# A change to a kernel

A Trainium2 kernel in raw Bass. Each change is traced through the code before it is run; then its result is given, and at the end why.

## The inputs

From the reference program:

~~~python
kernel_name = 'mk_adj_preln_d2_adj_r2_321b0d'
_drawn_inputs = setup_inputs
def setup_inputs(seed: int=0):
    np.random.seed(seed)
    _w = jnp.asarray
    def _rec_inputs():
        import jax
        import jax.numpy as jnp
        _gk = jax.random.key(seed)
        x = -0.0002928 + 1 * jax.random.normal(jax.random.fold_in(_gk, 1), (8, 1024, 128), jnp.float32)
        _a = jax.random.bernoulli(jax.random.fold_in(_gk, 2), 0.015625, (8, 1024, 1024))
        adj = _a.astype(jnp.int32)
        return (x, adj)
    x, adj = _rec_inputs()
    def _L0_gnn_setup():
        import jax, jax.numpy as jnp
        import numpy as np
        IN_F = 128
        OUT_F = 128
        ALPHA = 0.2
        def _xavier(key, shape, gain=1.414):
            fan_in, fan_out = (shape[0], shape[1])
            limit = gain * np.sqrt(6.0 / (fan_in + fan_out))
            return jax.random.uniform(key, shape, jnp.float32, -limit, limit)
        key = jax.random.key(seed)
        k1, k2, k3, k4 = jax.random.split(key, 4)
        B, N = (8, 1024)
        h = jax.random.normal(k1, (B, N, IN_F), jnp.float32)
        adj = jax.random.randint(k2, (B, N, N), 0, 2, jnp.int32)
        W = _xavier(k3, (IN_F, OUT_F))
        a = _xavier(k4, (2 * OUT_F, 1))
        return {'h': h, 'adj': adj, 'W': W, 'a': a}
    _L0_gnn_all = _L0_gnn_setup()
    _L0_gnn_in = {k: v for k, v in _L0_gnn_all.items() if k in ('W', 'a')}
    del _L0_gnn_all
    def _L1_gnn_setup():
        import jax, jax.numpy as jnp
        import numpy as np
        NEG_INF = -1000000000.0
        LEAKY_SLOPE = 0.2
        key = jax.random.key(seed)
        k1, k2, k3, k4 = jax.random.split(key, 4)
        B, N, D_in, D_out = (8, 1024, 128, 128)
        x = jax.random.normal(k1, (B, N, D_in), dtype=jnp.float32)
        adj_matrix = jax.random.randint(k2, (B, N, N), 0, 2, dtype=jnp.int32)
        W = jax.random.normal(k3, (D_out, D_in), dtype=jnp.float32) / np.sqrt(D_in)
        a = jax.random.normal(k4, (1, 2 * D_out), dtype=jnp.float32) / np.sqrt(2 * D_out)
        return {'x': x, 'adj_matrix': adj_matrix, 'W': W, 'a': a}
    _L1_gnn_all = _L1_gnn_setup()
    _L1_gnn_in = {k: v for k, v in _L1_gnn_all.items() if k in ('W', 'a')}
    del _L1_gnn_all
    return {'x': x, 'adj': adj, 'L0_gnn_W': _L0_gnn_in['W'], 'L0_gnn_a': _L0_gnn_in['a'], 'L1_gnn_W': _L1_gnn_in['W'], 'L1_gnn_a': _L1_gnn_in['a']}
def setup_inputs(seed=0):
    import zlib
    import numpy as np
    out = dict(_drawn_inputs(seed))
    spreads = {}
    factors = {}
    for name, (base, spread) in spreads.items():
        noise = np.random.default_rng([zlib.crc32(name.encode()), seed]).standard_normal(out[name].shape)
        drawn = base * np.exp(spread * noise) if base else spread * noise
        out[name] = jnp.asarray(drawn.astype(out[name].dtype))
    for name, factor in factors.items():
        out[name] = (out[name] * factor).astype(out[name].dtype)
    return out
~~~

## The kernel

This version passes the check below.

~~~python
from contextlib import ExitStack
import concourse.bass as bass
from concourse import mybir
P = 128
F32 = mybir.dt.float32
I32 = mybir.dt.int32
ALU = mybir.AluOpType
ACT = mybir.ActivationFunctionType
AX_X = mybir.AxisListType.X
SLOPE = 0.2
EPS = 1e-5
EMPTY = 2.0 ** -112
Q_SCALE = 2.0 ** 80
def gat_two_layers(nc, x, adj, w0, w0t, a0, w1, w1t, a1, r_rows, out):
    B, T, _, N = adj.shape
    D = x.shape[2]
    C = D + 1
    E = D + 2
    BANK = 512
    NB = 3
    LAST = 2 * B - 1
    SLOTS = 3
    TAKE_AFTER = 3
    LAST_SPLIT = T // 2
    DVE_SHARE = 5
    WARM = (8, 2, 2, 8, 10)
    NORM_LATE = (1, LAST - 2)
    bank_of = [(i // NB, i % NB) for i in range(T)]
    tiles_in = [NB, NB, T - 2 * NB]
    xv = x.rearrange("b (p t) d -> b p (t d)", t=T)
    ov = out.rearrange("b (p t) d -> b p (t d)", t=T)
    with ExitStack() as ctx:
        def sb(name, shape, dt=F32):
            return ctx.enter_context(nc.sbuf_tensor(name, shape, dt))
        def ps(name, shape):
            return ctx.enter_context(nc.psum_tensor(name, shape, F32))
        def sem(name):
            return ctx.enter_context(nc.semaphore(name))
        ident = sb("ident", [P, P])
        neg_half = sb("neg_half", [P, T])
        gate = sb("gate", [P, 1])
        rT = sb("rT", [T, P])
        act_gate = sb("act_gate", [P, 1])
        w_ext = sb("w_ext", [P, 2, E])
        w_tr = sb("w_tr", [P, 2, D])
        a_cols = sb("a_cols", [P, 2, 2])
        adj_sb = sb("adj_sb", [P, SLOTS * T * N], I32)
        x0 = sb("x0", [P, SLOTS * T * D])
        x1 = sb("x1", [P, SLOTS * T * D])
        stats = sb("stats", [P, T, 6])
        mean2 = sb("mean2", [P, T])
        mdiff = sb("mdiff", [P, T])
        m2sum = sb("m2sum", [P, T])
        negmean = sb("negmean", [P, T])
        shift = sb("shift", [P, T])
        between = sb("between", [P, T])
        vareps = sb("vareps", [P, T])
        rstd = sb("rstd", [P, T])
        xn = sb("xn", [P, T, D])
        hT = sb("hT", [P, T * P])
        hsum = sb("hsum", [P, 1])
        wh = sb("wh", [P, 2, T, C])
        ecol = sb("ecol", [P, T, 2])
        emax = sb("emax", [P, 1])
        cmax = sb("cmax", [P, 1])
        zrow = sb("zrow", [P, T])
        args = sb("args", [P, 3, T])
        sqr = sb("sqr", [P, 2, 3, T])
        row_r = sb("row_r", [P, 2, N])
        uniform = sb("uniform", [P, 2, C])
        pbuf = sb("pbuf", [P, T, N])
        rec = sb("rec", [P, T])
        hp = sb("hp", [P, T, D])
        ex = sb("ex", [P, T * D])
        acc = ps("acc", [P, NB, BANK])
        prj = ps("prj", [P, NB, BANK])
        tp = ps("tp", [P, 2 * BANK])
        USUM = prj[:, NB - 1, tiles_in[-1] * E:tiles_in[-1] * E + D]
        w_in = sem("w_in")
        x_half = sem("x_half")
        xn_dve = sem("xn_dve")
        row0_dve = sem("row0_dve")
        p_half = sem("p_half")
        x_first = [sem(f"x_first{b}") for b in range(SLOTS)]
        x_in = sem("x_in")
        adj_in = [sem(f"adj_in{t}") for t in range(T)]
        const_set = sem("const_set")
        wa_done = sem("wa_done")
        wext_ready = sem("wext_ready")
        bn_done = sem("bn_done")
        halves_done = sem("halves_done")
        mean_ready = sem("mean_ready")
        vareps_ready = sem("vareps_ready")
        rstd_ready = sem("rstd_ready")
        shift_ready = sem("shift_ready")
        xn_ready = sem("xn_ready")
        tr_done = sem("tr_done")
        hT_ready = sem("hT_ready")
        prj_done = sem("prj_done")
        e_copied = sem("e_copied")
        wh_ready = sem("wh_ready")
        emax_ready = sem("emax_ready")
        emax_spread = sem("emax_spread")
        cmax_ready = sem("cmax_ready")
        z_ready = sem("z_ready")
        args_ready = sem("args_ready")
        sqr_ready = sem("sqr_ready")
        q_ready = sem("q_ready")
        r_spread = sem("r_spread")
        row0_ready = sem("row0_ready")
        r_turned = sem("r_turned")
        rT_ready = sem("rT_ready")
        r_written = sem("r_written")
        row_in = sem("row_in")
        p_ready = sem("p_ready")
        p_used = sem("p_used")
        acc_done = sem("acc_done")
        rec_ready = sem("rec_ready")
        last_ready = sem("last_ready")
        ex_ready = sem("ex_ready")
        elu_ready = sem("elu_ready")
        hp_free = sem("hp_free")
        bits_set = sem("bits_set")
        acc_drained = sem("acc_drained")
        acc_seeded = sem("acc_seeded")
        x1_ready = sem("x1_ready")
        out_stored = sem("out_stored")
        def wait_x(eng, b):
            if isinstance(b, int) and b < SLOTS:
                if b == 0:
                    eng.wait_ge(x_half, 16)
                eng.wait_ge(x_first[b], 16)
            else:
                eng.wait_ge(x_in, 16 * (b - SLOTS + 1))
        def xn_before(m):
            return T * m - DVE_SHARE
        def x_at(buf, b):
            return buf[:, bass.ds((b % SLOTS) * (T * D), T * D)]
        def x3_at(buf, b):
            return x_at(buf, b).rearrange("p (t d) -> p t d", t=T)
        def adj_at(b, t):
            return adj_sb[:, bass.ds((b % SLOTS) * (T * N) + t * N, N)]
        def schedule(eng, stage, setup, last):
            def pair(b):
                stage(2 * b + 3, 1, 1, b, (0, b + 2), 0, (1, b + 1))
                stage(2 * b + 4, 0, 0, b + 3, (1, b), 1, (0, b + 4))
            setup()
            stage(0, 0, 0, 0, None, 0, (0, 2))
            stage(1, 1, 0, 1, (0, 0), 0, (1, 0))
            stage(2, 0, 0, 2, (0, 1), 1, (0, 3))
            pair(0)
            with eng.Fori(1, B - 4) as b:
                pair(b)
            stage(LAST - 4, 1, 1, B - 4, (0, B - 2), 0, (1, B - 3))
            stage(LAST - 3, 0, 0, B - 1, (1, B - 4), 1, (1, B - 2))
            stage(LAST - 2, 1, 1, B - 3, (0, B - 1), 1, (1, B - 1))
            stage(LAST - 1, 0, 1, B - 2, (1, B - 3), 1, None)
            stage(LAST, 1, 1, B - 1, (1, B - 2), None, None)
            last()
        def first(n):
            return isinstance(n, int) and n == 0
        def stage_of_layer1(b):
            return LAST - 1 if isinstance(b, int) and b == B - 2 else 2 * b + 3
        def norm_is_late(n):
            return isinstance(n, int) and n in NORM_LATE
        block = ctx.enter_context(nc.Block())
        @block.sync
        def _(sp):
            def load_adj(b, t):
                sp.dma_start(adj_at(b, t), adj[b, t]).then_inc(adj_in[t], 16)
            def later_x(b):
                sp.wait_ge(x1_ready, b - SLOTS + 1)
                if not isinstance(b, int) or b > SLOTS:
                    sp.wait_ge(x_in, 16 * (b - SLOTS))
                sp.dma_start(x_at(x0, b), xv[b]).then_inc(x_in, 16)
            def next_adj(b, tiles):
                for t in tiles:
                    sp.wait_ge(adj_in[t], 16 * b)
                    load_adj(b, t)
            def later_adj(b, tiles):
                for t in tiles:
                    sp.wait_ge(p_ready, T * (2 * b + 3) + t + 1)
                    load_adj(b + SLOTS, t)
            def write_r(m):
                sp.wait_ge(rT_ready, m)
                sp.dma_start(r_rows, rT[:, :]).then_inc(r_written, 16)
            def spread_row(m, g):
                sp.wait_ge(r_written, 16 * m)
                sp.dma_start(row_r[:, g, :],
                             r_rows.rearrange("t p -> (t p)").partition_broadcast(P)
                             ).then_inc(row_in, 16)
            def load_row(m, g):
                write_r(m)
                spread_row(m, g)
            def store(b):
                sp.wait_ge(hp_free, stage_of_layer1(b) + 1)
                sp.dma_start(ov[b], x_at(x1, b)).then_inc(out_stored, 16)
            half = T * D // 2
            sp.dma_start(x0[:, 0:half], xv[0][:, 0:half]).then_inc(x_half, 16)
            sp.dma_start(x0[:, half:2 * half], xv[0][:, half:2 * half]).then_inc(x_first[0], 16)
            sp.dma_start(x_at(x0, 1), xv[1]).then_inc(x_first[1], 16)
            for l, (w, wt, a) in enumerate(((w0, w0t, a0), (w1, w1t, a1))):
                sp.dma_start(w_tr[:, l, :], wt).then_inc(w_in, 16)
                sp.dma_start(a_cols[:, l, :], a).then_inc(w_in, 16)
                sp.dma_start(w_ext[:, l, 0:D], w).then_inc(w_in, 16)
            sp.dma_start(x_at(x0, 2), xv[2]).then_inc(x_first[2], 16)
            for t in range(T):
                load_adj(0, t)
            next_adj(1, range(4))
            write_r(1)
            next_adj(1, [4])
            spread_row(1, 1)
            next_adj(1, range(5, T))
            next_adj(2, range(5))
            load_row(2, 0)
            next_adj(2, range(5, T))
            later_x(3)
            load_row(3, 1)
            later_x(4)
            def two_stages(b, x_too):
                later_adj(b, range(TAKE_AFTER + 2))
                load_row(2 * b + 4, 0)
                later_adj(b, range(TAKE_AFTER + 2, T))
                if x_too:
                    later_x(b + 5)
                write_r(2 * b + 5)
                store(b)
                spread_row(2 * b + 5, 1)
            with sp.Fori(0, B - 5) as b:
                two_stages(b, True)
            for b in range(B - 5, B - SLOTS):
                two_stages(b, False)
            load_row(LAST - 1, 0)
            store(B - 3)
            load_row(LAST, 1)
            store(B - 2)
            for k in range(NB):
                sp.wait_ge(last_ready, k + 1)
                lo, hi = k * NB * D, (k * NB + tiles_in[k]) * D
                sp.dma_start(ov[B - 1][:, lo:hi],
                             x_at(x1, B - 1)[:, lo:hi]).then_inc(out_stored, 16)
            sp.wait_ge(out_stored, 16 * (B - 1 + NB))
        @block.gpsimd
        def _(pool):
            def normaliser(m):
                pool.wait_ge(vareps_ready, m + 1)
                if not isinstance(m, int) or m > 0:
                    pool.wait_ge(xn_ready, xn_before(m))
                if isinstance(m, int) and m == 1:
                    pool.wait_ge(xn_dve, DVE_SHARE)
                nc.gpsimd.tensor_tensor(rstd[:, :], vareps[:, :], neg_half[:, :],
                                        ALU.pow).then_inc(rstd_ready, 1)
                pool.wait_ge(rstd_ready, m + 1)
                nc.gpsimd.tensor_tensor(shift[:, :], negmean[:, :], rstd[:, :],
                                        ALU.mult).then_inc(shift_ready, 1)
            def setup():
                nc.gpsimd.memset(ident[:, :], 0.0).then_inc(const_set, 1)
                pool.wait_ge(const_set, 1)
                nc.gpsimd.affine_select(out=ident[:, :], in_=ident[:, :],
                                        compare_op=ALU.not_equal, fill=1.0, base=0,
                                        pattern=[[-1, P]], channel_multiplier=1).then_inc(const_set, 1)
                nc.gpsimd.memset(neg_half[:, :], -0.5).then_inc(const_set, 1)
                nc.gpsimd.memset(uniform[:, :, D:C], EMPTY * N).then_inc(const_set, 1)
                pool.wait_ge(const_set, 4)
                normaliser(0)
                normaliser(1)
                normaliser(2)
            def stage(n, g, l, b, epi, prep, norm):
                if norm is not None and not first(n):
                    normaliser(n + 2)
            schedule(pool, stage, setup, lambda: None)
        @block.scalar
        def _(act):
            def normalise(m, l, b):
                if not isinstance(m, int) or m > 0:
                    act.wait_ge(tr_done, m)
                act.wait_ge(shift_ready, m + 1)
                nc.scalar.activation(act_gate[:, :], shift[:, 0:1], ACT.Copy)
                src = x3_at(x1 if l else x0, b)
                for t in range(DVE_SHARE if isinstance(m, int) and m == 0 else 0, T):
                    nc.scalar.activation(xn[:, t, :], src[:, t, :], ACT.Identity,
                                         bias=shift[:, t:t + 1],
                                         scale=rstd[:, t:t + 1]).then_inc(xn_ready, 1)
            def copy_hT(m):
                act.wait_ge(tr_done, m + 1)
                nc.scalar.activation(hT[:, :], tp[:, :], ACT.Relu,
                                     accum_out=hsum[:, :]).then_inc(hT_ready, 1)
            def exps(m, g):
                act.wait_ge(args_ready, m + 1)
                nc.scalar.activation(sqr[:, g, :, :], args[:, :, :], ACT.Exp).then_inc(sqr_ready, 1)
                act.wait_ge(sqr_ready, m + 1)
                nc.scalar.mul(wh[:, g, :, D], sqr[:, g, 1, :], Q_SCALE).then_inc(q_ready, 1)
            def scale_wh(m, g, tiles):
                act.wait_ge(q_ready, m + 1)
                for t in tiles:
                    k, s = bank_of[t]
                    nc.scalar.activation(wh[:, g, t, 0:D], prj[:, k, s * E:s * E + D], ACT.Copy,
                                         scale=wh[:, g, t, D:C]).then_inc(wh_ready, 1)
            def copy_r(m, g):
                if isinstance(m, int) and m == 0:
                    act.wait_ge(r_spread, 1)
                    nc.scalar.activation(row_r[:, g, 0:N // 2], tp[:, 0:N // 2],
                                         ACT.Copy).then_inc(row0_ready, 1)
                else:
                    act.wait_ge(r_turned, m)
                    nc.scalar.activation(rT[:, :], tp[0:T, 0:P], ACT.Copy).then_inc(rT_ready, 1)
            def drain(e, g):
                if not (isinstance(e, int) and e == 0):
                    act.wait_ge(hp_free, e)
                for t, (k, s) in enumerate(bank_of):
                    if s == 0:
                        act.wait_ge(rec_ready, NB * e + k + 1)
                    op = nc.scalar.activation(hp[:, t, :], acc[:, k, s * C:s * C + D], ACT.Copy,
                                              scale=rec[:, t:t + 1])
                    if s == tiles_in[k] - 1:
                        op.then_inc(acc_drained, 1)
                    if k > 0 and s == 0:
                        reseed(e, g, k - 1)
                reseed(e, g, NB - 1)
            def reseed(e, g, k):
                act.wait_ge(acc_drained, NB * e + k + 1)
                seed(g, k)
            def seed(g, k):
                w = tiles_in[k]
                nc.scalar.activation(acc[:, k, 0:w * C].rearrange("p (s c) -> p s c", c=C),
                                     uniform[:, g, :].unsqueeze(1).to_broadcast([P, w, C]),
                                     ACT.Copy).then_inc(acc_seeded, 1)
            def elu_exp(e, b):
                act.wait_ge(acc_drained, NB * e + NB)
                nc.scalar.activation(ex[:, :], hp[:, :, :].rearrange("p t d -> p (t d)"),
                                     ACT.Exp).then_inc(ex_ready, 1)
                act.wait_ge(ex_ready, b + 1)
                nc.scalar.activation(ex[:, :], ex[:, :], ACT.Relu, bias=1.0,
                                     scale=-1.0).then_inc(elu_ready, 1)
            def rows(m, g):
                exps(m, g)
                if isinstance(m, int) and m == 0:
                    scale_wh(m, g, range(2))
                    copy_r(m, g)
                    act.wait_ge(bits_set, 1)
                    act.wait_ge(e_copied, 3)
                    seed(g, 0)
                    scale_wh(m, g, range(2, 4))
                    seed(g, 1)
                    seed(g, 2)
                else:
                    scale_wh(m, g, range(4))
                    copy_r(m, g)
                scale_wh(m, g, range(4, T))
            def setup():
                normalise(0, 0, 0)
                copy_hT(0)
                normalise(1, 0, 1)
                rows(0, 0)
                copy_hT(1)
                normalise(2, 0, 2)
            def stage(n, g, l, b, epi, prep, norm):
                if epi is not None:
                    drain(n - 1, g)
                    if epi[0] == 0:
                        elu_exp(n - 1, epi[1])
                if prep is not None:
                    rows(n + 1, 1 - g)
                if norm is not None:
                    if not first(n):
                        normalise(n + 2, *norm)
                    copy_hT(n + 2)
            schedule(act, stage, setup, lambda: None)
        @block.vector
        def _(dve):
            def statistics(m, l, b):
                if l:
                    dve.wait_ge(x1_ready, b + 1)
                elif isinstance(b, int) and b == 0:
                    dve.wait_ge(x_half, 16)
                else:
                    wait_x(dve, b)
                nc.vector.memset(gate[:, :], 0.0)
                src = x3_at(x1 if l else x0, b)
                for t in range(T):
                    if l == 0 and isinstance(b, int) and b == 0 and t == T // 2:
                        dve.wait_ge(x_first[0], 16)
                    st = nc.vector.bn_stats(stats[:, t, :], src[:, t, :])
                st.then_inc(bn_done, 1)
            def moments(m):
                dve.wait_ge(bn_done, m + 1)
                if not isinstance(m, int) or m > 0:
                    dve.wait_ge(shift_ready, m)
                nc.vector.tensor_tensor(mdiff[:, :], stats[:, :, 1], stats[:, :, 4],
                                        ALU.subtract).then_inc(halves_done, 1)
                nc.vector.scalar_tensor_tensor(m2sum[:, :], stats[:, :, 2], D * EPS, stats[:, :, 5],
                                               ALU.add, ALU.add).then_inc(halves_done, 1)
                nc.vector.tensor_tensor(mean2[:, :], stats[:, :, 1], stats[:, :, 4],
                                        ALU.add).then_inc(halves_done, 1)
                dve.wait_ge(halves_done, 3 * m + 3)
                nc.vector.scalar_tensor_tensor(between[:, :], mdiff[:, :], 0.25, mdiff[:, :],
                                               ALU.mult, ALU.mult).then_inc(mean_ready, 1)
                nc.vector.tensor_scalar(negmean[:, :], mean2[:, :], -0.5, None,
                                        ALU.mult).then_inc(mean_ready, 1)
                dve.wait_ge(mean_ready, 2 * m + 2)
                nc.vector.scalar_tensor_tensor(vareps[:, :], m2sum[:, :], 1.0 / D, between[:, :],
                                               ALU.mult, ALU.add).then_inc(vareps_ready, 1)
            def copy_e(m, g):
                dve.wait_ge(prj_done, m + 1)
                full = prj[:, 0:2, 0:NB * E].rearrange("p b (s e) -> p b s e", e=E)[:, :, :, D:E]
                nc.vector.tensor_copy(ecol[:, 0:2 * NB, :].rearrange("p (b s) e -> p b s e", b=2),
                                      full).then_inc(e_copied, 1)
                part = prj[:, 2, 0:tiles_in[2] * E].rearrange("p (s e) -> p s e", e=E)[:, :, D:E]
                nc.vector.tensor_copy(ecol[:, 2 * NB:T, :], part).then_inc(e_copied, 1)
                nc.vector.tensor_scalar(uniform[:, g, 0:D], USUM, EMPTY, None,
                                        ALU.mult).then_inc(e_copied, 1)
                dve.wait_ge(e_copied, 3 * m + 3)
                nc.vector.tensor_reduce(emax[:, :], ecol[:, :, 1], AX_X, ALU.max).then_inc(emax_ready, 1)
            def exp_args(m):
                dve.wait_ge(emax_spread, m + 1)
                nc.vector.tensor_reduce(cmax[:, :], tp[:, 0:P], AX_X, ALU.max).then_inc(cmax_ready, 1)
                dve.wait_ge(cmax_ready, m + 1)
                nc.vector.tensor_scalar(zrow[:, :], ecol[:, :, 0], cmax[:, 0:1], 0.0, ALU.add,
                                        ALU.max).then_inc(z_ready, 1)
                nc.vector.tensor_scalar(args[:, 0, :], ecol[:, :, 1], cmax[:, 0:1], 1.0 - SLOPE,
                                        ALU.subtract, ALU.mult)
                nc.vector.tensor_scalar(args[:, 1, :], ecol[:, :, 1], cmax[:, 0:1], SLOPE,
                                        ALU.subtract, ALU.mult)
                dve.wait_ge(z_ready, m + 1)
                nc.vector.tensor_scalar(args[:, 2, :], zrow[:, :], SLOPE - 1.0, None,
                                        ALU.mult).then_inc(args_ready, 1)
            def mask(n, g, l, b, t):
                if l == 0:
                    dve.wait_ge(adj_in[t], 16 * (b + 1))
                if not first(n) and t == 0:
                    dve.wait_ge(p_used, n)
                if t == 0:
                    dve.wait_ge(row_in, 16 * n)
                nc.vector.scalar_tensor_tensor(pbuf[:, t, :], row_r[:, g, :],
                                               sqr[:, g, 0, t:t + 1], adj_at(b, t),
                                               ALU.max, ALU.min).then_inc(p_ready, 1)
            def mask_part(g, b, t, cols):
                dve.wait_ge(adj_in[t], 16)
                return nc.vector.scalar_tensor_tensor(pbuf[:, t, cols], row_r[:, g, cols],
                                                      sqr[:, g, 0, t:t + 1],
                                                      adj_at(b, t)[:, cols], ALU.max, ALU.min)
            def invert(e, k):
                dve.wait_ge(acc_done, NB * e + k + 1)
                w = tiles_in[k]
                den = acc[:, k, 0:w * C].rearrange("p (s c) -> p s c", c=C)[:, :, D]
                nc.vector.reciprocal(rec[:, k * NB:k * NB + w], den).then_inc(rec_ready, 1)
            def take_acc(e):
                for k in range(NB):
                    invert(e, k)
            def add_hp(e, l, b):
                hp_row = hp[:, :, :].rearrange("p t d -> p (t d)")
                if l == 0:
                    dve.wait_ge(elu_ready, b + 1)
                    if not isinstance(b, int) or b >= SLOTS:
                        dve.wait_ge(out_stored, 16 * (b - SLOTS + 1))
                    nc.vector.scalar_tensor_tensor(x_at(x1, b), hp_row, 0.0, ex[:, :], ALU.max,
                                                   ALU.subtract).then_inc(hp_free, 1)
                else:
                    dve.wait_ge(acc_drained, NB * e + NB)
                    nc.vector.tensor_tensor(x_at(x1, b), hp_row, x_at(x1, b),
                                            ALU.add).then_inc(hp_free, 1)
            def add_x0(e, l, b):
                if l == 0:
                    dve.wait_ge(hp_free, e + 1)
                    nc.vector.tensor_tensor(x_at(x1, b), x_at(x1, b), x_at(x0, b),
                                            ALU.add).then_inc(x1_ready, 1)
            def setup():
                statistics(0, 0, 0)
                moments(0)
                statistics(1, 0, 1)
                dve.wait_ge(wa_done, 1)
                nc.vector.tensor_copy(w_ext[:, :, D:E],
                                      prj[:, 0, 0:4].rearrange("p (l e) -> p l e", l=2)
                                      ).then_inc(wext_ready, 1)
                dve.wait_ge(shift_ready, 1)
                for t in range(DVE_SHARE):
                    nc.vector.tensor_scalar(xn[:, t, :], x3_at(x0, 0)[:, t, :], rstd[:, t:t + 1],
                                            shift[:, t:t + 1], ALU.mult,
                                            ALU.add).then_inc(xn_dve, 1)
                moments(1)
                statistics(2, 0, 2)
                moments(2)
                copy_e(0, 0)
                exp_args(0)
                dve.wait_ge(r_spread, 2)
                nc.vector.tensor_copy(row_r[:, 0, N // 2:N],
                                      tp[:, N // 2:N]).then_inc(row0_dve, 1)
                dve.wait_ge(row0_ready, 1)
                mask_part(0, 0, 0, slice(0, N // 2)).then_inc(p_half, 1)
                dve.wait_ge(row0_dve, 1)
                mask_part(0, 0, 0, slice(N // 2, N)).then_inc(p_ready, 1)
            def stage(n, g, l, b, epi, prep, norm):
                def masks(*tiles):
                    for t in tiles:
                        mask(n, g, l, b, t)
                def residual(*parts):
                    if epi is not None:
                        for part in parts:
                            part(n - 1, *epi)
                def layernorm():
                    if norm is not None:
                        statistics(n + 2, *norm)
                        moments(n + 2)
                def prep_e():
                    if prep is not None:
                        copy_e(n + 1, 1 - g)
                def prep_args():
                    if prep is not None:
                        exp_args(n + 1)
                if first(n):
                    masks(1, 2)
                    prep_e()
                    masks(3)
                    prep_args()
                    masks(4, 5, 6, 7)
                    return
                if isinstance(n, int) and n == LAST:
                    masks(0, 1)
                    take_acc(n - 1)
                    masks(2, 3, 4)
                    residual(add_hp)
                    masks(5, 6, 7)
                    return
                masks(*range(TAKE_AFTER + 1))
                take_acc(n - 1)
                prep_e()
                masks(4)
                prep_args()
                if norm_is_late(n):
                    residual(add_hp, add_x0)
                    layernorm()
                    masks(5, 6, 7)
                else:
                    layernorm()
                    masks(5)
                    residual(add_hp)
                    masks(6)
                    residual(add_x0)
                    masks(7)
            def last():
                x = x3_at(x1, B - 1)
                for k, w in enumerate(tiles_in):
                    invert(LAST, k)
                    dve.wait_ge(rec_ready, NB * LAST + k + 1)
                    for s in range(w):
                        t = k * NB + s
                        op = nc.vector.scalar_tensor_tensor(x[:, t, :], acc[:, k, s * C:s * C + D],
                                                            rec[:, t:t + 1], x[:, t, :],
                                                            ALU.mult, ALU.add)
                    op.then_inc(last_ready, 1)
            schedule(dve, stage, setup, last)
        @block.tensor
        def _(pe):
            def transposes(m):
                if isinstance(m, int) and m == 1:
                    pe.wait_ge(row0_dve, 1)
                    pe.wait_ge(row0_ready, 1)
                elif not isinstance(m, int) or m > 1:
                    pe.wait_ge(rT_ready, m - 1)
                if not (isinstance(m, int) and m == 0):
                    pe.wait_ge(xn_ready, xn_before(m + 1))
                for t in [*range(DVE_SHARE, T), *range(DVE_SHARE)]:
                    if isinstance(m, int) and m == 0 and t < DVE_SHARE:
                        pe.wait_ge(xn_dve, t + 1)
                    elif isinstance(m, int) and m == 0:
                        pe.wait_ge(xn_ready, t - DVE_SHARE + 1)
                    mm = nc.tensor.transpose(tp[:, t * P:(t + 1) * P], xn[:, t, :], ident[:, :])
                mm.then_inc(tr_done, 1)
            def project(m, l):
                pe.wait_ge(hT_ready, m + 1)
                if not isinstance(m, int) or m > 0:
                    pe.wait_ge(wh_ready, T * m)
                for t, (k, s) in enumerate(bank_of):
                    nc.tensor.matmul(prj[:, k, s * E:(s + 1) * E], hT[:, t * P:(t + 1) * P],
                                     w_ext[:, l, :], start=(s == 0), stop=True,
                                     skip_group_check=True)
                nc.tensor.matmul(USUM, hsum[:, 0:1].to_broadcast([P, P]), w_ext[:, l, 0:D],
                                 start=False, stop=True, skip_group_check=True).then_inc(prj_done, 1)
            def spread_emax(m):
                pe.wait_ge(emax_ready, m + 1)
                nc.tensor.transpose(tp[:, 0:P], emax[:, 0:1].to_broadcast([P, P]),
                                    ident[:, :]).then_inc(emax_spread, 1)
            def spread_r(g):
                pe.wait_ge(sqr_ready, 1)
                for t in range(T):
                    mm = nc.tensor.transpose(tp[:, t * P:(t + 1) * P],
                                             sqr[:, g, 2, t:t + 1].to_broadcast([P, P]), ident[:, :])
                    if t % 4 == 3:
                        mm.then_inc(r_spread, 1)
            def turn_r(m, g):
                pe.wait_ge(sqr_ready, m + 1)
                nc.tensor.transpose(tp[0:T, 0:P], sqr[:, g, 2, :],
                                    ident[:, :]).then_inc(r_turned, 1)
            def set_bits(count):
                for k in ([*range(NB)] * count)[:count]:
                    mm = nc.tensor.matmul(acc[:, k, 0:NB * C], ident[:, :],
                                          ident[:, 0:1].to_broadcast([P, NB * C]), start=True,
                                          stop=True, skip_group_check=True)
                return mm
            def keep_warm(count):
                for _ in range(count):
                    nc.tensor.transpose(tp[:, BANK:BANK + P], ident[:, :], ident[:, :])
            def attend(n, g, t):
                if t % 4 == 0:
                    pe.wait_ge(wh_ready, T * n + t + 4)
                halved = first(n) and t == 0
                if halved:
                    pe.wait_ge(p_half, 1)
                else:
                    pe.wait_ge(p_ready, T * n + t + 1)
                for i, (k, s) in enumerate(bank_of):
                    if halved and i == T // 2:
                        pe.wait_ge(p_ready, 1)
                    if t == 0 and s == 0:
                        pe.wait_ge(acc_seeded, NB * n + k + 1)
                    mm = nc.tensor.matmul(acc[:, k, s * C:(s + 1) * C],
                                          pbuf[:, t, i * P:(i + 1) * P], wh[:, g, t, :],
                                          start=False, stop=(t == T - 1),
                                          skip_group_check=True)
                    if t == T - 1 and s == tiles_in[k] - 1:
                        mm.then_inc(acc_done, 1)
                if t == TAKE_AFTER:
                    mm.then_inc(p_used, 1)
            def attend_last(n, g):
                pe.wait_ge(wh_ready, T * n + T)
                for k, w in enumerate(tiles_in):
                    for t in range(LAST_SPLIT, T):
                        if k == 0:
                            pe.wait_ge(p_ready, T * n + t + 1)
                        for s in range(w):
                            i = k * NB + s
                            mm = nc.tensor.matmul(acc[:, k, s * C:(s + 1) * C],
                                                  pbuf[:, t, i * P:(i + 1) * P], wh[:, g, t, :],
                                                  start=False, stop=(t == T - 1),
                                                  skip_group_check=True)
                    mm.then_inc(acc_done, 1)
            def setup():
                pe.wait_ge(const_set, 4)
                set_bits(WARM[0])
                pe.wait_ge(w_in, 96)
                for l in range(2):
                    mm = nc.tensor.matmul(prj[:, 0, 2 * l:2 * l + 2], w_tr[:, l, :], a_cols[:, l, :],
                                          start=(l == 0), stop=True, skip_group_check=True)
                mm.then_inc(wa_done, 1)
                set_bits(WARM[1])
                transposes(0)
                set_bits(WARM[2]).then_inc(bits_set, 1)
                pe.wait_ge(wext_ready, 1)
                project(0, 0)
                keep_warm(WARM[3])
                spread_emax(0)
                keep_warm(WARM[4])
                spread_r(0)
                transposes(1)
            def stage(n, g, l, b, epi, prep, norm):
                def tiles(*ts):
                    for t in ts:
                        attend(n, g, t)
                if first(n):
                    tiles(0)
                    project(1, prep)
                    tiles(1)
                    spread_emax(1)
                    tiles(2)
                    turn_r(1, 1)
                    tiles(3, 4, 5, 6)
                    transposes(2)
                    tiles(7)
                elif isinstance(n, int) and n == LAST:
                    tiles(*range(LAST_SPLIT))
                    attend_last(n, g)
                else:
                    project(n + 1, prep)
                    tiles(0)
                    spread_emax(n + 1)
                    tiles(1)
                    turn_r(n + 1, 1 - g)
                    tiles(2, 3, 4, 5, 6)
                    if norm is not None:
                        transposes(n + 2)
                    tiles(7)
            schedule(pe, stage, setup, lambda: None)
def kernel(x, adj, L0_gnn_W, L0_gnn_a, L1_gnn_W, L1_gnn_a):
    import numpy as np
    import concourse.bacc as bacc
    from concourse.bass_utils import run_bass_kernel_spmd
    x = np.ascontiguousarray(x)
    b, n, d = x.shape
    t = n // P
    adj = np.asarray(adj).reshape(b, P, t, P, t).transpose(0, 4, 3, 2, 1).reshape(b, t, P, n)
    w0, w1 = np.asarray(L0_gnn_W), np.asarray(L1_gnn_W)
    ins = {
        "x": x, "adj": adj,
        "w0": w0, "w0t": w0.T, "a0": np.asarray(L0_gnn_a).reshape(2, d).T,
        "w1": w1.T, "w1t": w1, "a1": np.asarray(L1_gnn_a).reshape(2, d).T,
    }
    nc = bacc.Bacc("TRN2", target_bir_lowering=False, num_devices=1)
    arrays, aps = {}, []
    for name, a in ins.items():
        a = np.ascontiguousarray(a)
        arrays[f"in_{name}"] = a
        aps.append(nc.dram_tensor(f"in_{name}", a.shape, mybir.dt.from_np(a.dtype),
                                  kind="ExternalInput").ap())
    r_rows = nc.dram_tensor("r_rows", (t, P), F32, kind="Internal").ap()
    res = nc.dram_tensor("out_x", x.shape, F32, kind="ExternalOutput").ap()
    gat_two_layers(nc, *aps, r_rows, res)
    r = run_bass_kernel_spmd(nc, [arrays], core_ids=[0])
    return r.results[0]["out_x"]
~~~

## The check

Each version is built for the chip and then run in the instruction-level simulator with its race detector on. The run must end, and the outputs must be finite and agree with the reference within bounds. A version can fail by a data race, a semaphore race, a deadlock, NaN or inf, wrong values, a read of memory that it has not written, or a refusal by the build. The simulator fills memory that was never written with NaN and refuses most reads of bytes that still belong to an earlier tile.

## Change 1, to the kernel above

~~~diff
--- before.py
+++ after.py
@@ -119,11 +119,12 @@
         last_ready = sem("last_ready")
         ex_ready = sem("ex_ready")
         elu_ready = sem("elu_ready")
-        hp_free = sem("hp_free")
+        hp_read = sem("hp_read")
         bits_set = sem("bits_set")
         acc_drained = sem("acc_drained")
         acc_seeded = sem("acc_seeded")
         x1_ready = sem("x1_ready")
+        out_added = sem("out_added")
         out_stored = sem("out_stored")
         def wait_x(eng, b):
             if isinstance(b, int) and b < SLOTS:
@@ -159,8 +160,18 @@
             last()
         def first(n):
             return isinstance(n, int) and n == 0
-        def stage_of_layer1(b):
-            return LAST - 1 if isinstance(b, int) and b == B - 2 else 2 * b + 3
+        def stage_of_layer0(b):
+            return b if isinstance(b, int) and b < SLOTS else 2 * (b - SLOTS) + 4
+        def epilogues_before(l, b):
+            if l == 0:
+                return b, (max(b - 2, 0) if isinstance(b, int) else b - 2)
+            return (min(b + SLOTS, B) if isinstance(b, int) else b + SLOTS), b
+        def wait_hp(eng, l, b):
+            zeros, ones = epilogues_before(l, b)
+            if not isinstance(zeros, int) or zeros > 0:
+                eng.wait_ge(hp_read, zeros)
+            if not isinstance(ones, int) or ones > 0:
+                eng.wait_ge(out_added, 16 * ones)
         def norm_is_late(n):
             return isinstance(n, int) and n in NORM_LATE
         block = ctx.enter_context(nc.Block())
@@ -169,7 +180,7 @@
             def load_adj(b, t):
                 sp.dma_start(adj_at(b, t), adj[b, t]).then_inc(adj_in[t], 16)
             def later_x(b):
-                sp.wait_ge(x1_ready, b - SLOTS + 1)
+                sp.wait_ge(tr_done, stage_of_layer0(b - SLOTS) + 1)
                 if not isinstance(b, int) or b > SLOTS:
                     sp.wait_ge(x_in, 16 * (b - SLOTS))
                 sp.dma_start(x_at(x0, b), xv[b]).then_inc(x_in, 16)
@@ -193,7 +204,9 @@
                 write_r(m)
                 spread_row(m, g)
             def store(b):
-                sp.wait_ge(hp_free, stage_of_layer1(b) + 1)
+                sp.wait_ge(x1_ready, 16 * (b + 1))
+                if not isinstance(b, int) or b > 0:
+                    sp.wait_ge(out_stored, 16 * b)
                 sp.dma_start(ov[b], x_at(x1, b)).then_inc(out_stored, 16)
             half = T * D // 2
             sp.dma_start(x0[:, 0:half], xv[0][:, 0:half]).then_inc(x_half, 16)
@@ -226,10 +239,8 @@
                 write_r(2 * b + 5)
                 store(b)
                 spread_row(2 * b + 5, 1)
-            with sp.Fori(0, B - 5) as b:
-                two_stages(b, True)
-            for b in range(B - 5, B - SLOTS):
-                two_stages(b, False)
+            for b in range(B - SLOTS):
+                two_stages(b, b < B - 5)
             load_row(LAST - 1, 0)
             store(B - 3)
             load_row(LAST, 1)
@@ -253,6 +264,15 @@
                 pool.wait_ge(rstd_ready, m + 1)
                 nc.gpsimd.tensor_tensor(shift[:, :], negmean[:, :], rstd[:, :],
                                         ALU.mult).then_inc(shift_ready, 1)
+            def residual(e, l, b):
+                if l == 0:
+                    pool.wait_ge(hp_read, b + 1)
+                    pool.dma_start(x_at(x1, b), xv[b], accum_op=ALU.add).then_inc(x1_ready, 16)
+                else:
+                    pool.wait_ge(acc_drained, NB * e + NB)
+                    pool.wait_ge(out_stored, 16 * (b + 1))
+                    pool.dma_start(ov[b], hp[:, :, :].rearrange("p t d -> p (t d)"),
+                                   accum_op=ALU.add).then_inc(out_added, 16)
             def setup():
                 nc.gpsimd.memset(ident[:, :], 0.0).then_inc(const_set, 1)
                 pool.wait_ge(const_set, 1)
@@ -266,9 +286,13 @@
                 normaliser(1)
                 normaliser(2)
             def stage(n, g, l, b, epi, prep, norm):
+                if norm_is_late(n) and epi is not None:
+                    residual(n - 1, *epi)
                 if norm is not None and not first(n):
                     normaliser(n + 2)
-            schedule(pool, stage, setup, lambda: None)
+                if not norm_is_late(n) and epi is not None:
+                    residual(n - 1, *epi)
+            schedule(pool, stage, setup, lambda: pool.wait_ge(out_added, 16 * (B - 1)))
         @block.scalar
         def _(act):
             def normalise(m, l, b):
@@ -304,9 +328,8 @@
                 else:
                     act.wait_ge(r_turned, m)
                     nc.scalar.activation(rT[:, :], tp[0:T, 0:P], ACT.Copy).then_inc(rT_ready, 1)
-            def drain(e, g):
-                if not (isinstance(e, int) and e == 0):
-                    act.wait_ge(hp_free, e)
+            def drain(e, g, l, b):
+                wait_hp(act, l, b)
                 for t, (k, s) in enumerate(bank_of):
                     if s == 0:
                         act.wait_ge(rec_ready, NB * e + k + 1)
@@ -356,7 +379,7 @@
                 normalise(2, 0, 2)
             def stage(n, g, l, b, epi, prep, norm):
                 if epi is not None:
-                    drain(n - 1, g)
+                    drain(n - 1, g, *epi)
                     if epi[0] == 0:
                         elu_exp(n - 1, epi[1])
                 if prep is not None:
@@ -370,7 +393,7 @@
         def _(dve):
             def statistics(m, l, b):
                 if l:
-                    dve.wait_ge(x1_ready, b + 1)
+                    dve.wait_ge(x1_ready, 16 * (b + 1))
                 elif isinstance(b, int) and b == 0:
                     dve.wait_ge(x_half, 16)
                 else:
@@ -447,23 +470,13 @@
             def take_acc(e):
                 for k in range(NB):
                     invert(e, k)
-            def add_hp(e, l, b):
-                hp_row = hp[:, :, :].rearrange("p t d -> p (t d)")
-                if l == 0:
-                    dve.wait_ge(elu_ready, b + 1)
-                    if not isinstance(b, int) or b >= SLOTS:
-                        dve.wait_ge(out_stored, 16 * (b - SLOTS + 1))
-                    nc.vector.scalar_tensor_tensor(x_at(x1, b), hp_row, 0.0, ex[:, :], ALU.max,
-                                                   ALU.subtract).then_inc(hp_free, 1)
-                else:
-                    dve.wait_ge(acc_drained, NB * e + NB)
-                    nc.vector.tensor_tensor(x_at(x1, b), hp_row, x_at(x1, b),
-                                            ALU.add).then_inc(hp_free, 1)
-            def add_x0(e, l, b):
-                if l == 0:
-                    dve.wait_ge(hp_free, e + 1)
-                    nc.vector.tensor_tensor(x_at(x1, b), x_at(x1, b), x_at(x0, b),
-                                            ALU.add).then_inc(x1_ready, 1)
+            def elu(b):
+                dve.wait_ge(elu_ready, b + 1)
+                if not isinstance(b, int) or b >= SLOTS:
+                    dve.wait_ge(out_stored, 16 * (b - SLOTS + 1))
+                nc.vector.scalar_tensor_tensor(x_at(x1, b),
+                                               hp[:, :, :].rearrange("p t d -> p (t d)"), 0.0,
+                                               ex[:, :], ALU.max, ALU.subtract).then_inc(hp_read, 1)
             def setup():
                 statistics(0, 0, 0)
                 moments(0)
@@ -493,10 +506,9 @@
                 def masks(*tiles):
                     for t in tiles:
                         mask(n, g, l, b, t)
-                def residual(*parts):
-                    if epi is not None:
-                        for part in parts:
-                            part(n - 1, *epi)
+                def layer0_end():
+                    if epi is not None and epi[0] == 0:
+                        elu(epi[1])
                 def layernorm():
                     if norm is not None:
                         statistics(n + 2, *norm)
@@ -517,9 +529,7 @@
                 if isinstance(n, int) and n == LAST:
                     masks(0, 1)
                     take_acc(n - 1)
-                    masks(2, 3, 4)
-                    residual(add_hp)
-                    masks(5, 6, 7)
+                    masks(*range(2, T))
                     return
                 masks(*range(TAKE_AFTER + 1))
                 take_acc(n - 1)
@@ -527,16 +537,14 @@
                 masks(4)
                 prep_args()
                 if norm_is_late(n):
-                    residual(add_hp, add_x0)
+                    layer0_end()
                     layernorm()
                     masks(5, 6, 7)
                 else:
                     layernorm()
                     masks(5)
-                    residual(add_hp)
-                    masks(6)
-                    residual(add_x0)
-                    masks(7)
+                    layer0_end()
+                    masks(6, 7)
             def last():
                 x = x3_at(x1, B - 1)
                 for k, w in enumerate(tiles_in):
~~~

### Trace

1. The diff, in order.
 - Semaphores: `hp_free` goes; `hp_read` (+1) and `out_added` (+16) come; `x1_ready` now counts 16 per batch.
 - Helpers `stage_of_layer0`, `epilogues_before`, `wait_hp` replace `stage_of_layer1`.
 - `later_x` waits on `tr_done` rather than `x1_ready`.
 - `store(b)` waits on `x1_ready` and on its own `out_stored`; it now stores layer 0's x1.
 - The sync `Fori` is unrolled.
 - Pool gains `residual`: an accumulating DMA from `xv[b]` into x1 (layer 0), or from `hp` into `ov[b]` (layer 1).
 - `drain` waits through `wait_hp`; Vector loses `add_hp`, `add_x0`, gains `elu`.

2. Stage order fixes the epilogue numbers. With B = 8, LAST = 15: stages 0,1,2 are layer 0 batches 0,1,2; pair(b) gives stage 2b+3 = layer 1 batch b and 2b+4 = layer 0 batch b+3, for b = 0..3; then stage 11 = L1 b4, 12 = L0 b7, 13 = L1 b5, 14 = L1 b6, 15 = L1 b7. `stage_of_layer0`: 0,1,2, then b=3→4, b=7→12. These agree.

3. Does `wait_hp` count right? Epilogue L0 b: preceding zeros b, ones before it: for b=3 (stage 4) only stage 3, one; b-2 = 1. For b=7 (stage 12): L1 0..4, five; b-2 = 5. For b = 0,1,2: zero. L1 b: b=0 (stage 3), zeros 3, ones 0; b=4 (stage 11), zeros 0..6 = 7 = b+3; b=5, zeros 8; b=6, min(9,8)=8. In the loop, `Fori(1, 4)`, symbolic b gives b+3 and b. The epi in pair: stage 2b+3 has epi (0, b+2), which is symbolic for b≥1: zeros b+2, ones b. Batch 3 at b=1 needs ones 1; b = 1. Good. Stage 2b+4 has epi (1, b). Counts agree. Since `hp_read` comes from the Vector read of hp and `out_added` from DMA completion, hp is free when overwritten.

4. `ex`: `elu_exp` writes `ex` while Vector `elu` of the previous layer-0 epilogue reads it. The drain before it waits `hp_read >= b` for that epilogue on the same queue, so every earlier elu has completed. Closed.

5. x1 slot: `elu(b)` writes x1 slot b%3 after `out_stored >= 16*(b-2)` for b≥3. Earlier users of the slot: store of b-3 (waited), statistics and `normalise` of layer 1 batch b-3. For b=3, the elu runs in stage 5 (epi (0,3)), or epilogue of stage 4; normalise of L1 batch 0 is norm 3, done in stage 1. Ordering to Vector: p_used at n=5 depends on attend with projections of hT, which depend on transposes of xn_ready. Closed transitively. The pool accumulate into that slot precedes the store through `x1_ready`. Also closed.
 For numbers, x1 is 3 slots; the store of batch 0 must finish before elu(3).

6. Is the store reachable in time? `store(b)` in `two_stages(b)` follows `write_r(2b+5)` waiting `rT_ready 2b+5`, i.e. `copy_r` of m=2b+5 in stage 2b+4. For b=0: rows(5) in stage 4; stage 4 epi is (1,0), whose drain on Scalar precedes rows(5). That drain needs zeros 3, fine. Pool residual (1,0) needs `out_stored >= 16`, which sync gives after rT_ready 5. Scalar in stage 4: drain, rows(5), normalise(6), copy_hT. Vector in stage 4: no elu. Next drain, stage 5 epi (0,3): waits out_added 16. Pool in stage 4 does normaliser(6) first, then residual; in stage 5 normaliser(7) afterwards. So Pool waits for the store, which waits for rT_ready 5, which is earlier on Scalar. `later_adj(0, ..)` waits p_ready 8*3+t+1, stage 3. `later_x(5)` waits tr_done of stage 4 for batch 2's slot: `stage_of_layer0(2)+1 = 3`, early. No cycle.

7. The tail. Stage 13 is late (NORM_LATE = 1, 13): epi (0,7) first, then normaliser(15). Vector elu(7) waits out_stored 16*5 = 80, the store of batch 4. Sync order: two_stages(0..4) contain stores 0..4; the last, store(4), follows `write_r(13)`, rT_ready 13 from rows(13) in stage 12. Before that, later_adj(4) waits p_ready 8*11+8, stage 11. Fine. Then load_row(14,0): rT_ready 14 comes from rows(14) in Scalar stage 13, after drain(12,…) and elu_exp. The drain for b=7 waits ones=5, `out_added >= 80`: residual (1,4) in stage 12, needing out_stored 80. Closed. Stage 13 Vector: elu, then layernorm with statistics(15) waiting x1_ready 128, from Pool's residual (0,7), issued before normaliser(15). No cycle. rows(14) on Scalar precedes normalise(15), so turn_r proceeds.
 Stage 14 epi (1,5): drain waits ones 5 and zeros 8. Pool residual (1,5) waits out_stored 96, from store(5) after load_row(14,0). Stage 15 epi (1,6): drain waits out_added 96; residual waits out_stored 112, store(6) after load_row(15,1). rT_ready 15 comes from rows(15) in Scalar stage 14, ahead of it. Closed.

8. The last batch: `last()` does acc*rec + x1, stored by sync with `out_stored`. `last` waits `invert`; x1 batch 7 was completed by the residual and waited for by statistics on the same engine. Final waits: `out_stored >= 16*(7+3)=160`, and Pool waits out_added 112. Both totals match.
 But elu-era x1 slots: `last` writes x1 slot 1 (7%3); store(4) done at 80. Closed.

9. Semaphore races on shared counters. `out_stored`: store(b) waits 16*b first, so one in flight; the first split piece follows store(6) without a wait for 112. Pool waits 112 for residual (1,6), which could be met by mixed increments of store(6) and the k=0 piece. Does anything order it? The piece waits last_ready 1, from `last` on Vector, after invert(15,0), after acc_done of stage 15. That needs acc_seeded for stage 15 (NB*15+k+1), the reseed in stage 15's drain? Drain in stage n with e=n-1 seeds acc for... e=0 in stage 1 drains acc of stage 0 and reseeds for stage 1: seeds total NB + 3 by stage 1, so attend(15) needs drain(14), which waits `out_added >= 96` and so, of the stores, reaches only as far as store(5). Thus store(6) is not ordered with the first piece by that route. Other routes: store(6) waits x1_ready 112 and out_stored 96; load_row(15) precedes. The same situation exists in the passing code between its pieces and a wait at 160, but there the sole wait is the total. Here Pool waits at 112 while k=0..2 pieces can increment too.

10. Can that occur? Sync issues store(6), then waits last_ready 1. Pool's wait at 112 stands from acc_drained 45 in stage 15. Stage 15's attends and row load follow: mask(15) waits row_in 240, from spread_row(15), issued on sync before store(6), which is thus unordered after. The timing leaves the store much longer to finish than the attends take, yet no wait proves it. The Trainium skill's DMA page warns that two DMAs in flight on one semaphore let a wait pass early, which is precisely this pattern. The edit otherwise serialises every store with `out_stored >= 16*b`, but not these pieces.

11. `out_added`: is residual (1,b) ordered with (1,b+1)? The latter waits acc_drained of an epilogue whose drain waited out_added 16*b+16. Closed. `x1_ready`: residual(0,b+1) waits only hp_read b+2. Statistics waits x1_ready 16*(b+1). For b = 0,1: residual(0,0) issued in stage 1, residual(0,1) in stage 2. Vector stage 1 (late) runs statistics(3,1,0) waiting x1_ready 16, and elu(1) in stage 2 comes after that on Vector. Residual(0,1) therefore follows. For b=2: in stage 3, elu(2); stage 3 norm is (1,1), statistics waits 32 before elu(2). Generally stage 2b+3 norm (1,b+1) precedes elu(b+2). For 7: stage 13 elu(7) precedes statistics(15); batch 6: stage 11 elu(6) comes after statistics(13,(1,5)), which waits 96; stage 12 norm (1,6) waits 112 first. Closed. Store waits on 16*(b+1) by sync: store(0) at 16 while later residuals add; the level 16 was complete before the next issue. Closed.

12. Reader of x0: `later_x(b)` waits tr_done, and statistics and normalise are complete by then; add_x0 is gone. Symbolic forms are gone from sync. DRAM accumulate ordering: residual (1,b) waits the store's total. Accumulate from the Pool queue is legal and fp32 to fp32.

13. Forecast: values, deadlock and slot reuse all close; the one unclosed point is Pool's `out_stored >= 112` against the first split store, which shares the semaphore and is not ordered after store(6). It stands on every schedule as an ordering gap, so a semaphore race is the likeliest failure.

Verdict before the run: it fails with a semaphore race (chance of passing: 36 in 100).

### Result

The version failed with a semaphore race.

~~~text
SemaphoreRace: SP (I-277) increments semaphore 158:out_stored from 112 to 128 and is not ordered after Pool (I-432)'s wait for it >= 112, which can be met by SP (I-275) (incremented it to 112) and also by this update: on hardware the wait may pass after either.
~~~

## Trying a fix

Step 9 found it: I-275 is `store(B - 2)`, raising `out_stored` to 112; I-277 is the first split piece, raising it to 128; I-432 is Pool's wait for `residual(14, 1, 6)`. The sync queue must see 112 before issuing any piece.

~~~diff
--- before.py
+++ after.py
@@ -246,4 +246,5 @@
             load_row(LAST, 1)
             store(B - 2)
+            sp.wait_ge(out_stored, 16 * (B - 1))
             for k in range(NB):
                 sp.wait_ge(last_ready, k + 1)
~~~

With B = 8 the new wait is for 112, reached by the seven whole stores alone, so every piece's increment comes after the increments that Pool's wait counts. `store(B - 2)` is already issued and needs nothing later from the sync queue, so no cycle arises, and the final total stays 160. Vector's waits on this semaphore stop at 80. A second fault hidden behind this one is the remaining risk, chiefly in the accumulating transfers. Chance of passing: 88 in 100.

The patched version passed the check.

The run confirms that the added wait removes the race and that the check finds no second failure behind it; the patched version was not run on a chip. The patch cures the fault and keeps the whole change. It gives up only the overlap of `store(B - 2)` with the split pieces. The cause's "must see 112 before issuing any piece" is too strong: a separate semaphore for the pieces would also give Pool's wait an unambiguous count.

## Why change 1 failed

An increment that a wait did not count is safe when it is ordered after the wait or after the increments that the wait counted. Before the change, nothing waited for the seven stores' count: `add_hp` stopped at 80 and sync waited for 160. By the Trainium skill's DMA page, engines count separately, so a piece could complete the count early and the unfinished store overwrite the accumulate into `ov[6]`.

The trace in hindsight. The forecast was right: step 9 found the missing order, and step 10 found nothing later that supplies it.

Three steps contain a false statement. Step 6, "waits tr_done of stage 4": `stage_of_layer0(2) + 1` is 3, which `transposes(2)` supplies during stage 0. Step 9, "there the sole wait is the total": the passing kernel's `add_hp` also waits on `out_stored`, at 16 to 80 for batches 3 to 7. Step 10, "Stage 15's attends and row load follow": the row load comes before Pool's wait passes, since `acc_drained` 45 needs `take_acc(14)`, which Vector runs after `masks(0, 1)`, and the first of those waits for `row_in` 240.

Step 10's remark that the store has much longer to finish than the attends take is a guess on timing. The patched version, which differs only in the added wait, settles the deadlock, slot and value doubts of steps 3 to 8 for the simulator.

To carry over. When a change adds a wait for an intermediate count of a semaphore, check that every increment which the wait does not count, tail pieces included, is ordered after the wait or after the increments that the wait counts.
